# A change to a kernel

A Trainium2 kernel in raw Bass. Each change is traced through the code before it is run; then its result is given, and at the end why.

## The inputs

From the reference program:

~~~python
kernel_name = 'mk_decoder_preln_d4_seqx_r8_a0a6e4'
~~~

The reference program's inputs, by name, type and shape:

~~~text
x: float32 [16, 128, 128]
ctx_1024: float32 [16, 128, 128]
fside_SxS2_0: float32 [128, 128]
L0_attn_W_attn: float32 [128, 384]
L0_attn_W_proj: float32 [128, 128]
L0_xattn_ifgate_w: float32 [16, 384]
L0_xattn_ifgate_b: float32 [16]
L0_xattn_outnorm_w: float32 [128]
L0_ffn_w_gate: float32 [128, 8]
L0_ffn_w_noise: float32 [128, 8]
L0_ffn_Wd: float32 [8, 128, 64]
L0_ffn_bd: float32 [8, 64]
L0_ffn_Wu: float32 [8, 64, 128]
L0_ffn_bu: float32 [8, 128]
L1_attn_rotation_params: float32 [16, 8]
L1_attn_entangle_params: float32 [16, 8]
L1_xattn_ln_g: float32 [128]
L1_xattn_ln_b: float32 [128]
L1_xattn_cln_g: float32 [128]
L1_xattn_cln_b: float32 [128]
L1_xattn_Wq: float32 [128, 1024]
L1_xattn_Wkv: float32 [128, 128]
L1_xattn_Wo: float32 [1024, 128]
L1_xattn_Wff1: float32 [128, 1024]
L1_xattn_Wff2: float32 [512, 128]
L1_ffn_W1: float32 [512, 128]
L1_ffn_b1: float32 [512]
L1_ffn_W2: float32 [128, 512]
L1_ffn_b2: float32 [128]
L1_ffn_scale: float32 []
L2_attn_W_in: float32 [128, 512]
L2_attn_conv_w: float32 [256, 1, 4]
L2_attn_conv_b: float32 [256]
L2_attn_W_x: float32 [256, 96]
L2_attn_W_dt: float32 [64, 256]
L2_attn_b_dt: float32 [256]
L2_attn_A_log: float32 [256, 16]
L2_attn_D_param: float32 [256]
L2_attn_W_out: float32 [256, 128]
L2_xattn_W_q: float32 [128, 1024]
L2_xattn_W_k: float32 [128, 1024]
L2_xattn_W_v: float32 [128, 1024]
L2_xattn_W_out: float32 [1024, 128]
L2_xattn_b_out: float32 [128]
L2_ffn_w_gate: float32 [352, 128]
L2_ffn_w_up: float32 [352, 128]
L2_ffn_w_down: float32 [128, 352]
L3_attn_Wq: float32 [128, 512]
L3_attn_bq: float32 [512]
L3_attn_Wk: float32 [128, 512]
L3_attn_bk: float32 [512]
L3_attn_Wv: float32 [128, 512]
L3_attn_bv: float32 [512]
L3_attn_Wo: float32 [512, 128]
L3_attn_bo: float32 [128]
L3_attn_alpha: float32 [8, 64]
L3_attn_aug_param: float32 [1, 8, 64]
L3_attn_ln_scale: float32 [128]
L3_attn_ln_bias: float32 [128]
L3_xattn_w: float32 [1, 1, 128]
L3_xattn_u: float32 [1, 1, 128]
L3_ffn_gate_w: float32 [14, 128]
L3_ffn_w1: float32 [14, 128, 256]
L3_ffn_b1: float32 [14, 256]
L3_ffn_w2: float32 [14, 256, 128]
L3_ffn_b2: float32 [14, 128]
~~~

## The kernel

This version passes the check below. Parts that the changes do not touch are left out, as marked.

~~~python
from contextlib import ExitStack
import numpy as np
import concourse.bass as bass
from concourse import mybir
from concourse.alu_op_type import AluOpType as ALU
F32 = mybir.dt.float32
BF16 = mybir.dt.bfloat16
U32 = mybir.dt.uint32
I32 = mybir.dt.int32
ACT = mybir.ActivationFunctionType
AX = mybir.AxisListType
P = 128
NB = 16
D = 128
QUAD = 4
NQ = NB // QUAD
TOK = NB * P
QT = QUAD * P
FP4 = 16
FP4_LINKS = 8
# ... lines 21 to 34 stand in the diff
    "l2_ffn": dict(wg=(128, 384), wu=(128, 384), wd=(128, 352)),
    "l3_attn": dict(wq=(128, 512), wk=(128, 512), wv=(128, 512), bq=(128, 4), bk=(128, 4), bv=(128, 4),
                    wo=(128, 512), bo=(1, 128), alpha=(128, 4), aug=(128, 4), ln_scale=(128, 128),
                    ln_bias=(128, 128), heads=(128, 32)),
    "l3_rwkv": dict(w=(128, 1), u=(128, 1)),
    "l3_moe": dict(gate=(128, 14), w1=(128, 3584), b1=(128, 28), w2=(128, 3584), b2=(14, 128)),
}
EARLY = ("l0_attn", "l0_mlstm", "l0_moe", "l1_attn", "l1_xattn", "l1_ffn")
def spans(group):
    at, out = 0, {}
    for name, (rows, cols) in LAYOUT[group].items():
# ... lines 46 to 48 left out
def full(G, group, name):
    _, lo, hi = spans(group)[0][name]
    return G.pack[group][:, lo:hi]
def whole(x):
    return isinstance(x, int)
def after(eng, sem, value):
    if whole(value) and value <= 0:
        return
    eng.wait_ge(sem, value)
def heads4(ap):
    return ap.rearrange("p (h k) -> p h k", h=4)
def along(ap, shape):
    return ap.unsqueeze(len(ap.shape)).broadcast_to(shape)
def bodies(eng, body):
    body(0, 0)
    with eng.Fori(0, NB // 2 - 1) as i:
        body(i, 1)
        body(i, 2)
    body(0, NB - 1)
    body(0, NB)
class Scope:
    def __init__(self, nc, G, tag):
        self.nc, self.G, self.tag, self.stack, self.sems = nc, G, tag, ExitStack(), []
# ... lines 72 to 77 left out
    def sb(self, name, shape, dt=F32):
        return self.stack.enter_context(self.nc.sbuf_tensor(f"{self.tag}_{name}", shape, dt))
    def sem(self, name):
        handle = self.nc.alloc_semaphore(f"{self.tag}_{name}")
        self.sems.append(handle)
        return handle
    def block(self):
        return self.stack.enter_context(self.nc.Block())
def clear_spent(nc, G, sp, spent):
    numbers = sorted(handle.num for handle in spent)
    start = 0
    for n in range(1, len(numbers) + 1):
        if n == len(numbers) or numbers[n] != numbers[n - 1] + 1:
            sp.sem_clear(range(numbers[start], numbers[n - 1] + 1))
            start = n
    G.cleared += spent
class Link:
    def __init__(self, eng, sem, base=0):
        self.eng, self.sem, self.base, self.n = eng, sem, base, 0
    def __call__(self, ins):
        self.n += 1
        ins.then_inc(self.sem, 1)
        self.eng.wait_ge(self.sem, self.base + self.n)
    def note(self, ins):
        self.n += 1
        ins.then_inc(self.sem, 1)
    def catch(self):
        self.eng.wait_ge(self.sem, self.base + self.n)
def row_stats(nc, s, src, eps, twice=False):
    HALF = NB // 2
    st = s.sb("st", [P, NB, 2, 3])
    small = s.sb("small", [P, 4, NB])
# ... lines 110 to 114 left out
    own_pool = s.sem("rstd_own")
    own, ready, rstd, exponent = s.sem("stats_own"), s.sem("var_ready"), s.sem("rstd"), s.sem("exponent")
    def stats_of(dve, half):
# ... lines 118 to 122 left out
        both, apart, spread, apart2 = (small[:, n, bs] for n in range(4))
# ... lines 124 to 130 left out
        nc.vector.tensor_scalar(ve[:, bs], apart2, 1.0 / D, eps, ALU.mult, ALU.add).then_inc(ready, 1)
# ... lines 132 to 150 left out
def variances(nc, dve, own, done, G, bs, eps, twice):
    st, both, apart, spread = (G.st[:, bs], *(G.spread[:, n, bs] for n in range(3)))
    link = Link(dve, own)
    link.note(nc.vector.tensor_tensor(apart, st[:, :, 0, 1], st[:, :, 1, 1], ALU.subtract))
    link.note(nc.vector.tensor_tensor(both, st[:, :, 0, 1], st[:, :, 1, 1], ALU.add))
    link(nc.vector.tensor_tensor(spread, st[:, :, 0, 2], st[:, :, 1, 2], ALU.add))
    link.note(nc.vector.tensor_scalar(G.mean[:, bs], both, 0.5, None, ALU.mult))
    link(nc.vector.tensor_tensor(apart, apart, apart, ALU.mult))
    link(nc.vector.scalar_tensor_tensor(apart, apart, D / 4, spread, ALU.mult, ALU.add))
    if twice:
        link(nc.vector.tensor_scalar(G.var[:, bs], apart, 1.0 / D, None, ALU.mult))
    nc.vector.tensor_scalar(G.rs[:, bs], apart, 1.0 / D, eps, ALU.mult, ALU.add).then_inc(done, 1)
def scales(nc, pool, own, done, G, bs, eps, twice):
# ... lines 164 to 177 left out
class Ahead:
    def __init__(self, nc, G, s, first=NB - QUAD, twice=False, eps=1e-5):
        self.nc, self.G, self.first, self.twice, self.eps = nc, G, first, twice, eps
        self.seen, self.own, self.own_pool = s.sem("ahead_seen"), s.sem("ahead_own"), s.sem("ahead_own_pool")
        self.ready, self.scaled = s.sem("ahead_ready"), s.sem("ahead_scaled")
        self.applied = 0
        G.begun = self
    def stats(self, b):
        self.nc.vector.bn_stats(self.G.st[:, b, :, :].rearrange("p a c -> p (a c)"), self.G.x[:, b, :]).then_inc(self.seen, 1)
    def variances(self, dve):
        dve.wait_ge(self.seen, self.first)
        variances(self.nc, dve, self.own, self.ready, self.G, slice(0, self.first), self.eps, self.twice)
    def scales(self, pool):
        pool.wait_ge(self.ready, 1)
        scales(self.nc, pool, self.own_pool, self.scaled, self.G, slice(0, self.first), self.eps, self.twice)
    def apply(self, eng, ops, n):
        eng.wait_ge(self.scaled, 1)
        for b in range(self.applied, self.applied + n):
            normal(ops, self.G, b)
        self.applied += n
# ... lines 198 to 208 left out
        self.nc, self.G, self.first, self.applied, self.twice, self.eps = nc, G, begun.first, begun.applied, begun.twice, begun.eps
        self.own, self.own_pool, self.ready, self.scaled = (s.sem(n) for n in ("rest_own", "rest_own_pool", "rest_ready", "rest_scaled"))
        self.normed = s.sem("rest_normed0"), s.sem("rest_normed1")
        self.bs = slice(self.first, NB)
    def variances(self, dve):
        variances(self.nc, dve, self.own, self.ready, self.G, self.bs, self.eps, self.twice)
    def scales(self, pool):
        pool.wait_ge(self.ready, 1)
        scales(self.nc, pool, self.own_pool, self.scaled, self.G, self.bs, self.eps, self.twice)
# ... lines 218 to 231 left out
def layernorm(nc, G, tag, weights, src=None, outT=None, eps=1e-5, gT=None, bT=None, also=None, also_act=None,
              also_pool=None, fetch=None, more=(), twice=False):
# ... lines 234 to 236 left out
        src, begun, G.begun = (lambda b: G.x[:, b, :]), G.begun, None
    first, G.started = not G.started, True
    spent, G.spent = G.spent, []
    for handle in G.cleared:
        nc.release_semaphore(handle)
    G.cleared = []
# ... lines 243 to 248 left out
        block = s.block()
        @block.sync
        def _(sp):
            if fetch:
                for group in EARLY:
                    sp.wait_ge(G.loaded[group], 16)
                sp.dma_start(G.pack[fetch], G.aps[fetch]).then_inc(G.loaded[fetch], 16)
            clear_spent(nc, G, sp, spent)
            for group in (weights, *more) if weights else ():
                sp.wait_ge(G.loaded[group], 16)
# ... lines 259 to 283 left out
        def _(pool):
            if first:
                nc.gpsimd.memset(G.neg_half[:], -0.5)
            if begun is None:
                for half in range(2):
                    rstd_of(pool, half)
            else:
                rest.early(pool, nc.gpsimd, 1)
                rest.scales(pool)
                rest.late(pool, nc.gpsimd, 1)
            if also_pool:
                also_pool(pool)
        @block.tensor
        def _(pe):
            if first:
                pe.wait_ge(G.loaded["const"], 16)
            for q in range(NQ):
                if begun is None:
                    pe.wait_ge(normed, QUAD * (q + 1))
                else:
                    rest.wait_normed(pe, q)
                for j in range(QUAD):
                    mm = nc.tensor.transpose(G.ps[:, q, j * P:(j + 1) * P], G.xn[:, q * QUAD + j, :], G.c["ident"])
                mm.then_inc(turned, 1)
# ... lines 308 to 322 left out
        self.tag, self.kvT, self.w, self.proj, self.own_keys, self.b_out, self.bias = tag, kvT, w, proj, own_keys, b_out, bias
        self.ahead = ahead
# ... lines 325 to 327 left out
def wide_attention(nc, G, cfg):
    U, DV = 4, 64
# ... lines 330 to 336 left out
    with Scope(nc, G, cfg.tag) as s:
# ... lines 338 to 340 left out
        biased = s.sb("biased", [P, 2, 512]) if cfg.bias else None
# ... lines 342 to 352 left out
        ahead = Ahead(nc, G, s) if cfg.ahead else None
        T_BANK, O_BANK, RING = 4, 5, (6, 7)
        names = [name for name, *_ in cfg.proj]
        N_Q, N_K, N_V = 2, sum(n[0] == "k" for n in names), sum(n[0] in "v" or n == "kv" for n in names)
        block = s.block()
# ... lines 358 to 420 left out
                    mm = nc.tensor.transpose(G.ps[:, T_BANK, g * P:(g + 1) * P], probs[:, t % 4, g, :], G.c["ident"])
# ... lines 422 to 448 left out
                nc.tensor.matmul(G.ps[:, T_BANK, 0:P], G.c["ones_row"], cfg.b_out, start=True, stop=True).then_inc(b_made, 1)
# ... lines 450 to 574 left out
def narrow_attention(nc, G, tag, w=None, q_scale=None):
    H, DH, U, VP = 16, 8, 2, 32
# ... lines 577 to 583 left out
    with Scope(nc, G, tag) as s:
# ... lines 585 to 601 left out
        ahead = Ahead(nc, G, s, twice=not projected)
        DONE = OUT_LAG + U * ahead.first
        O_BANK, X_BANK = 6, 7
        Q, K, V, E = (slice(n * P, (n + 1) * P) for n in range(4))
        block = s.block()
# ... lines 607 to 643 left out
                    mm = nc.tensor.transpose(T_all[:, g * P:(g + 1) * P], probs[:, t % 4, g, :], G.c["ident"])
# ... lines 645 to 671 left out
                        mm = nc.tensor.transpose(G.ps[:, X_BANK, i * P:(i + 1) * P], oT[:, b % 2, i, :], G.c["ident"])
# ... lines 673 to 693 left out
            def take(b):
                act.wait_ge(p_made, b + 1)
                after(act, scored, U * (b - 1))
                after(act, k_ready, b - 1)
                nc.scalar.copy(k_sb[:, b % 2, :], G.ps[:, X_BANK, K])
                nc.scalar.activation(q_sb[:, b % 2, :], G.ps[:, X_BANK, Q], ACT.Copy, scale=SCALE).then_inc(q_set, 1)
                after(act, summed, U * (b - 3))
                nc.scalar.copy(v_sb[:, b % 4, :, 0:DH], by_head(G.ps[:, X_BANK, V], H)).then_inc(p_taken, 1)
# ... lines 702 to 746 left out
            def add(b):
                dve.wait_ge(out_made, b + 1)
                nc.vector.tensor_tensor(G.x[:, b, :], G.x[:, b, :], G.ps[:, X_BANK, E], ALU.add).then_inc(added, 1)
            def seen(b):
                dve.wait_ge(added, b + 1)
                ahead.stats(b)
                if b + 1 == ahead.first:
                    ahead.variances(dve)
# ... lines 755 to 785 left out
        def _(pool):
# ... lines 787 to 802 left out
            for t in range(STEPS + OUT_LAG + 1):
                b, s_ = at(t)
                if projected and 0 < t <= STEPS:
                    v = t - 1
                    pool.wait_ge(row_inverted, v + 1)
                    part = probs[:, v % 4, :, :]
# ... lines 809 to 818 left out
def l1_attn(nc, G):
    w = G.w["l1_attn"]
    with Scope(nc, G, "l1_attn_in") as s:
        q_scale = s.sb("q_scale", [P, 1])
        own = s.sem("own")
        def prepare(dve):
            nc.vector.scalar_tensor_tensor(q_scale[:], w["rot"], 8 ** -0.5, w["ent"], ALU.mult, ALU.mult).then_inc(own, 1)
        layernorm(nc, G, "l1_attn", "l1_attn", also=prepare)
        narrow_attention(nc, G, "l1_attn", q_scale=q_scale[:])
class Wkv:
    def __init__(self, nc, G, s):
        self.nc, self.G, self.w = nc, G, G.w["l3_rwkv"]
# ... lines 831 to 839 left out
        self.zeroed, self.exped, self.own, self.own_set, self.summed, self.den_set, self.num_set, self.inverted, self.used = (
            s.sem("wkv_" + n) for n in (
                "zeroed", "exped", "own", "own_set", "summed", "den_set", "num_set", "inverted", "used"))
    def exponentials(self, act):
        nc, G = self.nc, self.G
# ... lines 845 to 850 left out
        nc, G = self.nc, self.G
        for rows in (self.ek, self.ekv):
# ... lines 853 to 856 left out
    def prepare(self, pool):
        self.earlier_values(pool)
        self.decay(pool)
# ... lines 860 to 868 left out
    def scan(self, dve, q):
# ... lines 870 to 872 left out
        quad = slice(q * QUAD, (q + 1) * QUAD)
# ... lines 874 to 878 left out
        for out, n in ((self.num, 0), (self.den, 1)):
            ins = nc.vector.tensor_tensor(out[:], scans[n][:, :, 0:P], scans[n + 2][:, :, 2:2 + P], ALU.add)
        ins.then_inc(self.summed, 1)
    def add_own(self, pool, q):
        nc, quad = self.nc, slice(q * QUAD, (q + 1) * QUAD)
        pool.wait_ge(self.summed, q + 1)
        nc.gpsimd.tensor_tensor(self.den[:], self.den[:], self.cur[:, quad, :], ALU.add).then_inc(self.den_set, 1)
        pool.wait_ge(self.own_set, 1)
        nc.gpsimd.tensor_tensor(self.num[:], self.num[:], self.cur_v[:, quad, :], ALU.add).then_inc(self.num_set, 1)
# ... lines 888 to 895 left out
def l1_xattn(nc, G):
    w = G.w["l1_xattn"]
    with Scope(nc, G, "l1_xattn_in") as s:
        wkv = Wkv(nc, G, s)
        layernorm(nc, G, "l1_xattn", "l1_xattn", gT=w["ln_g"], bT=w["ln_b"], twice=True, also_act=wkv.exponentials,
                  also_pool=wkv.prepare)
# ... lines 902 to 905 left out
def swiglu(nc, G, w, wkv):
    CH = 4
    with Scope(nc, G, "swiglu") as s:
        gate = s.sb("gate", [P, 2, QT])
        hidden = s.sb("hidden", [P, CH, QT])
        made, gated, multiplied, out_made, added = (s.sem(n) for n in ("made", "gated", "multiplied", "out_made", "added"))
        ahead = Ahead(nc, G, s)
        block = s.block()
        @block.tensor
        def _(pe):
            def up(q, cs):
                for c in cs:
                    after(pe, multiplied, CH * q + c - 1)
                    for bank, chunk in ((2 * (c % 2), CH + c), (2 * (c % 2) + 1, c)):
                        mm = nc.tensor.matmul(G.ps[:, bank, :], w["wff1"][:, chunk * P:(chunk + 1) * P],
                                              G.xnT[:, bass.ds(q * QUAD, QUAD), :], start=True, stop=True)
                    mm.then_inc(made, 1)
            def down(q):
                pe.wait_ge(multiplied, CH * (q + 1))
                after(pe, added, q)
                for j in range(QUAD):
                    for c in range(CH):
                        mm = nc.tensor.matmul(G.ps[:, 4, j * P:(j + 1) * P], hidden[:, c, j * P:(j + 1) * P],
                                              w["wff2"][:, c * P:(c + 1) * P], start=c == 0, stop=c == CH - 1)
                mm.then_inc(out_made, 1)
# ... lines 931 to 938 left out
        def _(act):
            with act.Fori(0, NQ) as q:
                for c in range(CH):
                    act.wait_ge(made, CH * q + c + 1)
                    if c < 2:
                        act.wait_ge(multiplied, CH * q)
                    else:
                        act.wait_ge(multiplied, CH * q + c - 1)
                    nc.scalar.activation(gate[:, c % 2, :], G.ps[:, 2 * (c % 2), :], ACT.Silu).then_inc(gated, 1)
        @block.vector
        def _(dve):
            def body(q):
# ... lines 951 to 963 left out
                nc.vector.tensor_tensor(x, x, heads4(G.ps[:, 4, :]), ALU.add).then_inc(added, 1)
# ... lines 965 to 969 left out
                ahead.stats(b)
        @block.gpsimd
        def _(pool):
            wkv.own_values(pool)
            for q in range(NQ):
                wkv.add_own(pool, q)
                if q == NQ - 1:
                    ahead.scales(pool)
# ... lines 978 to 1103 stand in the diff
        bias = s.sb("bias", [P, 16, P])
        own = s.sem("own")
        def prepare(dve):
            for i in range(16):
                nc.vector.tensor_scalar(bias[:, i, :], w["bias"], 2.0 ** -(wide_head(i // 4, i % 4) + 1), None, ALU.mult)\
                  .then_inc(own, 1)
        layernorm(nc, G, "l2_xattn", "l2_xattn", also=prepare)
        wide_attention(nc, G, Wide(
            tag="l2_xattn", kvT=G.ctxT, own_keys=True,
# ... lines 1113 to 1137 left out
def l0_moe(nc, G):
    w = G.w["l0_moe"]
    E, CH = 8, 4
    layernorm(nc, G, "l0_moe", "l0_moe")
    with Scope(nc, G, "l0_moe") as s:
        logits = s.sb("logits", [P, NB, E])
        top8 = s.sb("top8", [P, NB, 8])
        work = s.sb("work", [P, 4, NB, E])
# ... lines 1146 to 1152 left out
        sel_e, bu = full(G, "const", "sel_e"), full(G, "l0_moe", "bu")
        (scored, own, padded, shifted, exped, gates_set, turned, gatesT_set, staged, made, relued, multiplied, out_made,
         added) = (s.sem(n) for n in ("scored", "own", "padded", "shifted", "exped", "gates_set", "turned", "gatesT_set",
                                      "staged", "made", "relued", "multiplied", "out_made", "added"))
        c_turned, c_stored = s.sem("c_turned"), s.sem("c_stored")
        C_BANK = (1, 2, 3, 1)
        ahead = Ahead(nc, G, s)
        block = s.block()
        @block.tensor
        def _(pe):
# ... lines 1163 to 1169 left out
                    mm = nc.tensor.transpose(G.ps[:, C_BANK[q], j * P:(j + 1) * P], G.wkv[:, q * QUAD + j, :], G.c["ident"])
# ... lines 1171 to 1173 left out
                mm = nc.tensor.transpose(G.ps[0:E, 4 + b // 4, (b % 4) * P:(b % 4 + 1) * P], gates[:, b, :], G.c["ident"])
            mm.then_inc(turned, 1)
            pe.wait_ge(gatesT_set, 1)
            with pe.Fori(0, NQ // 2) as i:
                for k in range(2):
# ... lines 1179 to 1191 left out
                    pe.wait_ge(staged, q + 1)
# ... lines 1193 to 1201 left out
        def _(act):
            def store_context(q):
                act.wait_ge(c_turned, q + 1)
                nc.scalar.activation(G.wkv[:, q * QUAD:(q + 1) * QUAD, :], heads4(G.ps[:, C_BANK[q], :]), ACT.Identity,
                                     bias=G.w["l1_xattn"]["cln_b"], scale=G.w["l1_xattn"]["cln_g"]).then_inc(c_stored, 1)
# ... lines 1207 to 1216 left out
            with act.Fori(0, NQ // 2) as i:
                for k in range(2):
                    q = 2 * i + k
                    for c in range(CH):
# ... lines 1221 to 1223 left out
                        nc.scalar.activation(hidden[:, c % 2, :], G.ps[:, 2 * (c % 2), :], ACT.Relu,
                                             bias=w["bd"][:, c:c + 1]).then_inc(relued, 1)
# ... lines 1226 to 1255 left out
        def _(pool):
            nc.gpsimd.memset(gatesT[:], 0.0).then_inc(padded, 1)
            nc.gpsimd.memset(gatesT_q[:], 0.0).then_inc(padded, 1)
            pool.wait_ge(gatesT_set, 1)
            with pool.Fori(0, NQ // 2) as i:
                for k in range(2):
                    q = 2 * i + k
                    pool.wait_ge(out_made, 2 * i)
                    nc.gpsimd.tensor_copy(gatesT_q[0:E, k, :].rearrange("p (b t) -> p b t", b=QUAD),
                                          gatesT[0:E, bass.ds(q * QUAD, QUAD), :]).then_inc(staged, 1)
            ahead.scales(pool)
def l0_mlstm(nc, G):
    w = G.w["l0_mlstm"]
    H, DH, CAP, EPS = 8, 16, 15.0, 5e-5
# ... lines 1270 to 1277 left out
        zeros = s.sb("zeros", [P, P])
# ... lines 1279 to 1314 left out
            nc.vector.tensor_scalar(bias15[:], w["bias"], 1.0 / CAP, None, ALU.mult)
# ... lines 1316 to 1319 left out
                link.note(nc.vector.tensor_scalar(minus[:, n, :], G.c["ident"][0:R3, 0:R3], -1.0, None, ALU.mult))
# ... lines 1321 to 1323 left out
            nc.vector.tensor_copy(thrice[:], G.c["ident"].rearrange("p (q k) -> p q k", q=NQ).unsqueeze(2)
                                  .broadcast_to([P, NQ, 3, 32]))
# ... lines 1326 to 1328 left out
        ahead = Ahead(nc, G, s, first=NB // 2)
        c_mean, c_rs, c_rstd, c_stats, c_scales = row_stats(nc, s, lambda b: context[:, b, :, :], 1e-5)
        E_BANK, S_BANK, O_BANK, R_BANK, G_BANK = (0, 1), (2, 3, 4, 5), 6, 7, (6, 7)
        block = s.block()
# ... lines 1333 to 1371 left out
            nc.tensor.transpose(G.ps[:, 6, 0:P], floor_row[:], G.c["ident"]).then_inc(cols_turned, 1)
# ... lines 1373 to 1406 left out
                    mm = nc.tensor.transpose(G.ps[:, R_BANK, at:at + P], o_sb[:, b % 2, g, :], G.c["ident"])
# ... lines 1408 to 1571 left out
def l2_mamba(nc, G):
    w = G.w["l2_mamba"]
    NS, TAPS = 16, 4
    M = 2 * NS
# ... lines 1576 to 1617 left out
        ahead = Ahead(nc, G, s)
        block = s.block()
# ... lines 1620 to 1686 left out
                nc.tensor.matmul(G.ps[:, SUM_BANK[half], :], G.c["ident"], hc[:, t % 4, half, :], start=False,
                                 stop=n == NS - 1).then_inc((sum0, sum1)[half], 1)
# ... lines 1689 to 1903 left out
            def add(q):
                dve.wait_ge(out_made, 2 * (q + 1))
                x = G.x[:, q * QUAD:(q + 1) * QUAD, :]
                nc.vector.tensor_tensor(x, x, bank4(OUT_BANK), ALU.add).then_inc(added, 1)
            for half in range(2):
                nc.vector.tensor_scalar(skip[:, half, :], G.c["ident"], w["d_skip"][:, half:half + 1], None, ALU.mult)
# ... lines 1910 to 1927 left out
                link.note(nc.vector.tensor_scalar(minus[:, n, :], G.c["ident"][0:3 * M, 0:3 * M], -1.0, None, ALU.mult))
# ... lines 1929 to 2000 left out
    scale, inverse = (m[:, 0:n] for m in small)
    blocks = lambda a: a.rearrange("p (n k) -> p n k", k=FP4)
    link(v.tensor_reduce(scale, src, AX.X, ALU.max, apply_absolute_value=True))
# ... lines 2004 to 2011 left out
def l2_ffn(nc, G):
    w = G.w["l2_ffn"]
    I = 352
    CH = [(0, 128), (128, 128), (256, 96)]
# ... lines 2016 to 2020 left out
        work = [s.sb(f"work{n}", [P, QUAD * I]) for n in range(2)]
        small = [s.sb(f"small{n}", [P, QUAD * I // FP4]) for n in range(2)]
# ... lines 2023 to 2031 left out
        ahead = Ahead(nc, G, s)
        block = s.block()
        blocks = lambda a: a.rearrange("p (n k) -> p n k", k=FP4)
# ... lines 2035 to 2072 left out
        def _(pool):
            ahead.scales(pool)
            ahead.apply(pool, nc.gpsimd, ahead.first)
# ... lines 2076 to 2088 left out
                    mm = nc.tensor.transpose(G.ps[:, 0, j * P:(j + 1) * P], xq[:, j, :], G.c["ident"])
# ... lines 2090 to 2155 left out
def l3_attn(nc, G):
    w = G.w["l3_attn"]
    H, DH, CH = 8, 64, 4
# ... lines 2159 to 2170 left out
        sel_e = full(G, "const", "sel_e")
# ... lines 2172 to 2178 left out
        small = s.sb("small", [P, 6, QUAD])
        both, apart, spread, mean, ve, rs = (small[:, n, :] for n in range(6))
# ... lines 2181 to 2187 left out
        ahead = Ahead(nc, G, s)
        Q_BANK, K_BANK, S_BANK, T_BANK, V_BANK, P_BANK, O_BANK = (0, 1), (2, 3), 4, 5, (6, 4), (7, 5), 3
        block = s.block()
# ... lines 2191 to 2208 left out
                    mm = nc.tensor.matmul(G.ps[:, O_BANK, j * P:(j + 1) * P], G.c["ones_row"], w["bo"], start=False, stop=True)
# ... lines 2210 to 2386 left out
        def _(pool):
            nc.gpsimd.memset(neg_half[:], -0.5).then_inc(exponent, 1)
            pool.wait_ge(exponent, 1)
            with pool.Fori(0, NQ) as q:
                pool.wait_ge(var_ready, q + 1)
                nc.gpsimd.tensor_tensor(rs, ve, neg_half[:], ALU.pow).then_inc(rstd, 1)
            ahead.scales(pool)
# ... lines 2394 to 2407 left out
            def seen(q):
                dve.wait_ge(added, q + 1)
                for b in range(QUAD * q, QUAD * (q + 1)):
                    ahead.stats(b)
                if QUAD * (q + 1) == ahead.first:
                    ahead.variances(dve)
# ... lines 2414 to 2426 left out
        def _(pool):
            rest.scales(pool)
            for q in range(NQ):
                quad = slice(q * QUAD, (q + 1) * QUAD)
                pool.wait_ge(gated, q + 1)
                nc.gpsimd.tensor_tensor(G.x[:, quad, :], G.x[:, quad, :], r[:, quad, :], ALU.add).then_inc(added, 1)
            ahead.scales(pool)
        @block.tensor
        def _(pe):
            for q in range(NQ):
                for j in range(QUAD):
                    mm = nc.tensor.transpose(G.ps[:, q, j * P:(j + 1) * P], G.wkv[:, q * QUAD + j, :], G.c["ident"])
                mm.then_inc(turned, 1)
        @block.scalar
        def _(act):
            for b in range(NB):
                if b in (0, LATE):
                    act.wait_ge(shifted, 1 if b == 0 else 2)
                nc.scalar.activation(r[:, b, :], G.x[:, b, :], ACT.Sigmoid, bias=shift[:, b:b + 1], scale=G.rs[:, b:b + 1])\
                  .then_inc(r_set, 1)
def l3_moe(nc, G):
    w = G.w["l3_moe"]
    E, CH = 14, 2
    layernorm(nc, G, "l3_moe", "l3_moe")
    with Scope(nc, G, "l3_moe") as s:
# ... lines 2452 to 2513 left out
        def _(pool):
            pool.wait_ge(gatesT_set, 1)
            with pool.Fori(0, NQ) as q:
                pool.wait_ge(bias_made, q)
                nc.gpsimd.tensor_copy(gates_one[:], gatesT[:, bass.ds(q * QUAD, QUAD), :]).then_inc(gated_copied, 1)
        @block.scalar
        def _(act):
# ... lines 2521 to 2525 left out
            with act.Fori(0, NQ) as q:
                for e in range(E):
                    act.wait_ge(h_made, E * q + e + 1)
                    act.wait_ge(y_made, E * q + max(e - 1, 0))
                    for c in range(CH):
                        ins = nc.scalar.activation(hidden[:, e % 2, c, :], G.ps[:, 2 * (e % 2) + c, :], ACT.Gelu,
                                                   bias=w["b1"][:, e * CH + c:e * CH + c + 1])
                    ins.then_inc(gelued, 1)
        @block.vector
        def _(dve):
# ... lines 2536 to 2552 left out
            with dve.Fori(0, NQ) as q:
# ... lines 2554 to 2561 left out
                quad = bass.ds(q * QUAD, QUAD)
                dve.wait_ge(summed, QUAD * E * (q + 1))
                dve.wait_ge(bias_made, q + 1)
                nc.vector.tensor_tensor(G.xn[:, quad, :], G.xn[:, quad, :], heads4(G.ps[:, 6, :]), ALU.add).then_inc(biased, 1)
                dve.wait_ge(biased, q + 1)
# ... lines 2567 to 2569 left out
                nc.vector.tensor_tensor(G.x[:, quad, :], G.x[:, quad, :], G.xn[:, quad, :], ALU.add).then_inc(added, 1)
def load(nc, G, aps):
    @G.first.sync
    def _(sp):
        half = NB // 2
        for n in range(2):
            sp.dma_start(G.x[:, n * half:(n + 1) * half, :], aps["x"][:, n * half:(n + 1) * half, :])\
              .then_inc(G.loaded[f"x{n}"], 16)
        for group in LAYOUT:
            if group == "l3_moe":
                continue
            sp.dma_start(G.pack[group], aps[group]).then_inc(G.loaded[group], 16)
            if group == "l0_attn":
                sp.dma_start(G.ctxT[:], aps["ctxT"]).then_inc(G.loaded["ctxT"], 16)
                sp.dma_start(G.ctx1, aps["ctx1"]).then_inc(G.loaded["ctx1"], 16)
def small_constants(nc, G, dve):
    dve.wait_ge(G.loaded["const"], 16)
# ... lines 2587 to 2591 left out
def store(nc, G, out):
    with Scope(nc, G, "store") as s:
        stored = s.sem("stored")
        block = s.block()
        @block.sync
        def _(sp):
            sp.dma_start(out, G.x[:]).then_inc(stored, 16)
            sp.wait_ge(stored, 16)
# ... lines 2600 to 2604 left out
def program(nc, aps, out, sublayers=None):
    stack = ExitStack()
    with stack:
        G = State()
        def sb(name, shape, dt=F32):
            return stack.enter_context(nc.sbuf_tensor(name, shape, dt))
# ... lines 2611 to 2626 left out
        for name in ("x0", "x1", "ctxT", "ctx1", *LAYOUT):
            G.loaded[name] = stack.enter_context(nc.semaphore(f"loaded_{name}"))
# ... lines 2629 to 2648 left out
        store(nc, G, out)
def constants():
    t = np.arange(P)
    n_values = 256 - 16 + 1
    values = 1.0 - np.power(np.linspace(0.0, 1.0, n_values, dtype=np.float32), np.float32(1.0 / np.e))
    values = np.concatenate([np.ones(15, np.float32), values.astype(np.float32)])
    back = t[:, None] - t[None, :]
    decay = np.where(back >= 0, values[np.clip(back, 0, P - 1)], 0.0)
    later = np.where(back >= 0, 0.0, NEG)
# ... lines 2658 to 2667 stand in the diff
def by_feature(v, rows=P):
    return v.reshape(-1, rows).T
def heads_of_64(w):
    return w.reshape(-1, 2, 2, 4, 64).transpose(0, 1, 3, 2, 4).reshape(-1, 1024)
def rows_of_64(w):
    return by_rows(w.reshape(2, 2, 4, 64, -1).transpose(0, 2, 1, 3, 4).reshape(1024, -1))
def rows_in_quadrants(w):
    spread = np.zeros((4, 4, 32, w.shape[1]))
# ... lines 2676 to 2679 left out
def laid_out(a):
# ... lines 2681 to 2684 left out
    L["l0_mlstm"] = dict(wg=by_rows(gates.T), bias=np.tile(a["L0_xattn_ifgate_b"].reshape(2, 8), (1, NB)).T,
                         gain=np.broadcast_to(a["L0_xattn_outnorm_w"], (P, D)))
    L["l0_moe"] = dict(wg=a["L0_ffn_w_gate"], wd=a["L0_ffn_Wd"].transpose(1, 0, 2).reshape(D, 512),
                       bd=by_feature(a["L0_ffn_bd"]), wu=by_rows(a["L0_ffn_Wu"].reshape(512, D)), bu=a["L0_ffn_bu"])
    L["l1_attn"] = dict(rot=a["L1_attn_rotation_params"].reshape(D, 1), ent=a["L1_attn_entangle_params"].reshape(D, 1))
    wkv = a["L1_xattn_Wkv"]
    L["l1_xattn"] = dict(ln_g=by_feature(a["L1_xattn_ln_g"]), ln_b=by_feature(a["L1_xattn_ln_b"]),
                         cln_g=by_feature(a["L1_xattn_cln_g"]), cln_b=by_feature(a["L1_xattn_cln_b"]),
# ... lines 2693 to 2699 stand in the diff
                         w_dt=np.concatenate([np.zeros_like(a["L2_attn_W_dt"]), a["L2_attn_W_dt"]]),
                         b_dt=by_feature(a["L2_attn_b_dt"]), a_log=by_rows(a["L2_attn_A_log"]),
                         d_skip=by_feature(a["L2_attn_D_param"]), w_out=by_rows(a["L2_attn_W_out"]))
    L["l2_xattn"] = dict(wq=heads_of_64(a["L2_xattn_W_q"]), wk=heads_of_64(a["L2_xattn_W_k"]), wv=a["L2_xattn_W_v"],
                         wo=rows_of_64(a["L2_xattn_W_out"]), b_out=a["L2_xattn_b_out"][None, :], bias=a["fside_SxS2_0"])
    rows352 = lambda m: by_rows(np.concatenate([m, np.zeros((384 - 352, D), m.dtype)]))
    L["l2_ffn"] = dict(wg=rows352(a["L2_ffn_w_gate"]), wu=rows352(a["L2_ffn_w_up"]), wd=a["L2_ffn_w_down"])
    heads = np.zeros((P, 4, 8))
# ... lines 2708 to 2715 left out
    L["l3_moe"] = dict(gate=a["L3_ffn_gate_w"].T, w1=a["L3_ffn_w1"].transpose(1, 0, 2).reshape(D, -1),
                       b1=by_feature(a["L3_ffn_b1"]), w2=by_rows(a["L3_ffn_w2"].reshape(-1, D)), b2=a["L3_ffn_b2"])
# ... lines 2718 to 2744 left out
~~~

## The check

Each version is built for the chip and then run in the instruction-level simulator with its race detector on. The run must end, and the outputs must be finite and agree with the reference within bounds. A version can fail by a data race, a semaphore race, a deadlock, NaN or inf, wrong values, a read of memory that it has not written, or a refusal by the build. The simulator fills memory that was never written with NaN and refuses most reads of bytes that still belong to an earlier tile.

## Change 1, to the kernel above

~~~diff
--- before.py
+++ after.py
@@ -21,14 +21,14 @@
 NEG = -1.0e30
 LAYOUT = {
     "const": dict(ident=(128, 128), mask_qk=(128, 128), mask_kq=(128, 128), decay=(128, 128),
-                  heads=(128, 16), heads16=(128, 8), sel_e=(8, 512), pairs=(128, 8), rows3=(128, 32), pair16=(128, 2)),
+                  heads=(128, 16), heads16=(128, 8), sel_e=(8, 512), low=(128, 56), rows3=(128, 32), pair16=(128, 2)),
     "l0_attn": dict(wq=(128, 128), wk=(128, 128), wv=(128, 128), wo=(128, 512)),
     "l0_mlstm": dict(wg=(128, 48), bias=(128, 2), gain=(128, 128)),
     "l0_moe": dict(wg=(128, 8), wd=(128, 512), bd=(128, 4), wu=(128, 512), bu=(8, 128)),
     "l1_attn": dict(rot=(128, 1), ent=(128, 1)),
     "l1_xattn": dict(ln_g=(128, 1), ln_b=(128, 1), cln_g=(128, 1), cln_b=(128, 1), wq=(128, 1024), wkk=(128, 128),
                      wv=(128, 64), wo=(128, 1024), wff1=(128, 1024), wff2=(128, 512)),
-    "l1_ffn": dict(w1=(128, 512), b1=(128, 4), w2=(128, 512), b2=(1, 128), scale=(128, 1)),
+    "l1_ffn": dict(w1=(128, 512), b1=(128, 4), w2=(128, 512), b2=(128, 128), scale=(128, 1)),
     "l2_mamba": dict(w_in=(128, 512), conv_w=(128, 8), conv_b=(128, 2), w_x=(128, 256), w_bc=(128, 192), w_dt=(128, 256),
                      b_dt=(128, 2), a_log=(128, 32), d_skip=(128, 2), w_out=(128, 256)),
     "l2_xattn": dict(wq=(128, 1024), wk=(128, 1024), wv=(128, 1024), wo=(128, 1024), b_out=(1, 128), bias=(128, 128)),
@@ -978,126 +978,156 @@
                 wkv.divide(pool, q)
 def l1_ffn(nc, G):
     w = G.w["l1_ffn"]
-    K = 32
-    layernorm(nc, G, "l1_ffn", "l1_ffn")
+    CH = ROWS = 4
+    DIAG, FOURS, OWN, QUARTER = (G.c["low"][:, lo:hi] for lo, hi in ((0, 4), (4, 8), (8, 24), (24, 56)))
     with Scope(nc, G, "l1_ffn") as s:
-        moved = s.sb("moved", [K, NB, D])
-        odd = s.sb("odd", [P, 2, D])
-        even1 = s.sb("even1", [P, 2, 512])
-        even2 = s.sb("even2", [P, 2, 512])
-        w1 = s.sb("w1", [P, 2, 512])
-        w2 = s.sb("w2", [P, 2, 512])
-        hT = s.sb("hT", [P, 2, 512])
-        zeroed, padded, shifted, staged, low1, low2, w1_set, w2_set, h_made, gelued, out_made, added = (
-            s.sem(n) for n in ("zeroed", "padded", "shifted", "staged", "low1", "low2", "w1_set", "w2_set", "h_made", "gelued",
-                               "out_made", "added"))
+        odd_at = s.sb("odd_at", [P, NB, ROWS, 32])
+        even_at = s.sb("even_at", [P, NB, 32])
+        near = s.sb("near", [P, QUAD, P])
+        even = s.sb("even", [P, P])
+        even_rows = s.sb("even_rows", [P, 2, QUAD, P])
+        z = s.sb("z", [P, P])
+        hT = s.sb("hT", [P, 2, CH, QT])
+        cleared, placed, biased, prepared, near_set, even_set, rows_set, h_made, gelued, z_made, z_set, out_made, added = (
+            s.sem(n) for n in ("cleared", "placed", "biased", "prepared", "near_set", "even_set", "rows_set", "h_made", "gelued",
+                               "z_made", "z_set", "out_made", "added"))
         n_blocks = spans("l2_ffn")[1] // FP4
-        work = [s.sb(f"work{n}", [P, n_blocks * FP4]) for n in range(2)]
-        small = [s.sb(f"small{n}", [P, n_blocks]) for n in range(2)]
+        part = n_blocks // 2
+        work = [s.sb(f"work{n}", [P, part * FP4]) for n in range(2)]
+        small = [s.sb(f"small{n}", [P, part]) for n in range(2)]
         fp4_own, w_rounded = s.sem("fp4_own"), s.sem("w_rounded")
+        def clear(pool):
+            nc.gpsimd.memset(odd_at[:], 0.0).then_inc(cleared, 1)
+            nc.gpsimd.memset(even_at[:], 0.0).then_inc(cleared, 1)
+        layernorm(nc, G, "l1_ffn", "l1_ffn", also_pool=clear)
         ahead = Ahead(nc, G, s)
+        OUT = 4, 7
+        near_ps, (even_ps, rows_ps, z_ps) = G.ps[:, 5, :], (G.ps[:, 6, n * P:(n + 1) * P] for n in range(3))
         block = s.block()
-        @block.sync
-        def _(sp):
-            sp.dma_start(moved[1:K, :, :], G.xn[0:K - 1, :, :]).then_inc(shifted, 16)
         @block.gpsimd
         def _(pool):
-            nc.gpsimd.memset(moved[0:1, :, :], 0.0).then_inc(zeroed, 1)
-            pool.wait_ge(zeroed, 1)
-            pool.wait_ge(shifted, 16)
-            pool.wait_ge(padded, 3)
-            def body(i, k):
-                b, slot = 2 * i + k, k % 2
-                if whole(b) and b >= NB:
-                    return
-                after(pool, low2, b - 1)
-                nc.gpsimd.tensor_copy(odd[0:K, slot, :], G.xn[0:K, b, :])
-                nc.gpsimd.tensor_tensor(even1[0:K, slot, :].rearrange("p (i a) -> p i a", i=4),
-                                        moved[:, b, :].unsqueeze(1).broadcast_to([K, 4, D]),
-                                        along(G.c["pairs"][0:K, 0:4], [K, 4, D]), ALU.mult)
-                nc.gpsimd.tensor_tensor(
-                    even2[0:K, slot, :].rearrange("k (r i p) -> k r i p", r=4, i=4),
-                    moved[:, b, :].rearrange("k (p r) -> k r p", r=4).unsqueeze(2).broadcast_to([K, 4, 4, 32]),
-                    along(G.c["pairs"][0:K, 4:8], [K, 4, 32]).unsqueeze(1).broadcast_to([K, 4, 4, 32]),
-                    ALU.mult).then_inc(staged, 1)
-            for b in range(NB):
-                body(0, b)
-                if b == NB - 2:
-                    ahead.scales(pool)
+            pool.wait_ge(cleared, 2)
+            for q in range(NQ):
+                quad = slice(q * QUAD, (q + 1) * QUAD)
+                nc.gpsimd.tensor_tensor(even_at[:, quad, 0:16].rearrange("p b (i r) -> p b i r", r=ROWS),
+                                        along(G.xnT[:, quad, 9:16:2], [P, QUAD, 4, ROWS]),
+                                        FOURS.unsqueeze(1).unsqueeze(1).broadcast_to([P, QUAD, 4, ROWS]), ALU.mult).then_inc(placed, 1)
+                for r in range(ROWS):
+                    ins = nc.gpsimd.tensor_copy(odd_at[:, quad, r, r:r + 13:4], G.xnT[:, quad, 10:17:2])
+                ins.then_inc(placed, 1)
+                x = G.x[:, quad, :]
+                nc.gpsimd.tensor_tensor(x, x, w["b2"].unsqueeze(1).broadcast_to([P, QUAD, P]), ALU.add).then_inc(biased, 1)
+            ahead.scales(pool)
+            ahead.apply(pool, nc.gpsimd, 4)
         @block.tensor
         def _(pe):
-            def body(i, k):
-                b, slot = 2 * i + k, k % 2
-                now, before = not whole(b) or b < NB, not whole(b) or b > 0
-                if now:
-                    pe.wait_ge(staged, b + 1)
-                    after(pe, w1_set, b)
-                    nc.tensor.matmul(G.ps[:, 0, :], odd[:, slot, :], even1[:, slot, :], start=True, stop=True)\
-                      .then_inc(low1, 1)
-                    after(pe, w2_set, b)
-                    nc.tensor.matmul(G.ps[:, 1, :], odd[:, slot, :], even2[:, slot, :], start=True, stop=True)\
-                      .then_inc(low2, 1)
-                if before:
-                    pe.wait_ge(gelued, b)
-                    after(pe, added, b - 1)
-                    for c in range(4):
-                        nc.tensor.matmul(G.ps[:, 4, 0:P], hT[:, 1 - slot, c * P:(c + 1) * P],
-                                         w2[:, 1 - slot, c * P:(c + 1) * P], start=c == 0, stop=False)
-                    nc.tensor.matmul(G.ps[:, 4, 0:P], G.c["ones_row"], w["b2"], start=False, stop=True).then_inc(out_made, 1)
-                if now:
-                    pe.wait_ge(w1_set, b + 1)
-                    after(pe, gelued, b - 1)
-                    for c in range(4):
-                        mm = nc.tensor.matmul(G.ps[:, 2 + slot, c * P:(c + 1) * P], w1[:, slot, c * P:(c + 1) * P],
-                                              G.xnT[:, b, :], start=True, stop=True)
-                    mm.then_inc(h_made, 1)
-            bodies(pe, body)
+            def prepare(q):
+                pe.wait_ge(placed, 2 * q + 1)
+                after(pe, near_set, q)
+                after(pe, even_set, q)
+                after(pe, rows_set, q)
+                quad = slice(q * QUAD, (q + 1) * QUAD)
+                for c in range(CH):
+                    nc.tensor.matmul(near_ps[32 * c:32 * c + QUAD, :], G.xnT[:, quad, 2 + 2 * c], G.xnT[:, quad, :], start=True, stop=True)
+                for c in range(CH):
+                    nc.tensor.matmul(even_ps[32 * c:32 * c + QUAD, :], G.xnT[:, quad, 1 + 2 * c], G.c["ident"], start=True, stop=True)
+                for j in range(QUAD):
+                    mm = nc.tensor.matmul(rows_ps[32 * j:32 * j + 32, :], even_at[:, q * QUAD + j, :],
+                                          QUARTER.unsqueeze(1).broadcast_to([P, 4, 32]), start=True, stop=True)
+                mm.then_inc(prepared, 1)
+            def up(q):
+                for c in range(CH):
+                    after(pe, gelued, CH * (q - 1) + c + 1)
+                    nc.tensor.matmul(G.ps[:, c, :], w["w1"][:, c * P:(c + 1) * P], G.xnT[:, q * QUAD:(q + 1) * QUAD, :],
+                                     start=True, stop=False, skip_group_check=True)
+                pe.wait_ge(near_set, q + 1)
+                pe.wait_ge(even_set, q + 1)
+                for c in range(CH):
+                    rows = slice(32 * c, 32 * c + QUAD)
+                    mm = nc.tensor.matmul(G.ps[:, c, :], even[rows, :], near[rows, :, :], start=False, stop=True, skip_group_check=True)
+                mm.then_inc(h_made, 1)
+            def down(q):
+                out = G.ps[:, OUT[q % 2], :]
+                pe.wait_ge(placed, 2 * q + 2)
+                after(pe, z_set, q)
+                pe.wait_ge(rows_set, min(q + 2, NQ))
+                for r in range(ROWS):
+                    pe.wait_ge(gelued, CH * q + r + 1)
+                    for j in range(QUAD):
+                        rows = slice(32 * j, 32 * j + 32)
+                        mm = nc.tensor.matmul(z_ps[rows, :], odd_at[:, QUAD * q + j, r, :], hT[:, q % 2, r, j * P:(j + 1) * P],
+                                              start=r == 0, stop=r == ROWS - 1, skip_group_check=True)
+                mm.then_inc(z_made, 1)
+                after(pe, added, q - 1)
+                for j in range(QUAD):
+                    for c in range(CH):
+                        nc.tensor.matmul(out[:, j * P:(j + 1) * P], hT[:, q % 2, c, j * P:(j + 1) * P], w["w2"][:, c * P:(c + 1) * P],
+                                         start=j == 0 and c == 0, stop=False, skip_group_check=True)
+                pe.wait_ge(z_set, q + 1)
+                pe.wait_ge(rows_set, q + 1)
+                mm = nc.tensor.matmul(out, z[:], even_rows[:, q % 2, :, :], start=False, stop=True, skip_group_check=True)
+                mm.then_inc(out_made, 1)
+            prepare(0)
+            up(0)
+            prepare(1)
+            for q in range(NQ):
+                if q + 1 < NQ:
+                    up(q + 1)
+                down(q)
+                if q + 2 < NQ:
+                    prepare(q + 2)
         @block.vector
         def _(dve):
-            def body(i, k):
-                b, slot = 2 * i + k, k % 2
-                now, before = not whole(b) or b < NB, not whole(b) or b > 0
-                if now:
-                    dve.wait_ge(low1, b + 1)
-                    after(dve, h_made, b - 1)
-                    nc.vector.scalar_tensor_tensor(w1[:, slot, :], G.ps[:, 0, :], w["scale"], w["w1"], ALU.mult,
-                                                   ALU.add).then_inc(w1_set, 1)
-                    dve.wait_ge(low2, b + 1)
-                    after(dve, out_made, b - 1)
-                    nc.vector.scalar_tensor_tensor(w2[:, slot, :], G.ps[:, 1, :], w["scale"], w["w2"], ALU.mult,
-                                                   ALU.add).then_inc(w2_set, 1)
-                if before:
-                    if b == NB:
-                        ahead.apply(dve, nc.vector, QUAD)
-                    dve.wait_ge(out_made, b)
-                    nc.vector.tensor_tensor(G.x[:, b - 1, :], G.x[:, b - 1, :], G.ps[:, 4, 0:P], ALU.add)\
-                      .then_inc(added, 1)
-                    dve.wait_ge(added, b)
-                    ahead.stats(b - 1)
-                    if b == ahead.first:
-                        ahead.variances(dve)
-                    if b in (NB - 2, NB - 1):
-                        ahead.apply(dve, nc.vector, QUAD)
-            for rows in (odd, even1, even2):
-                nc.vector.memset(rows[:], 0.0).then_inc(padded, 1)
-            dve.wait_ge(G.loaded["l2_ffn"], 16)
             blocks = G.pack["l2_ffn"].rearrange("p (n k) -> p n k", k=FP4)
-            fp4(nc, Link(dve, fp4_own), blocks, blocks, work, small, w_rounded)
-            for b in range(NB + 1):
-                body(0, b)
+            def take(q):
+                dve.wait_ge(prepared, q + 1)
+                after(dve, h_made, q)
+                nc.vector.tensor_tensor(near[:], heads4(near_ps), along(DIAG, [P, QUAD, P]), ALU.mult).then_inc(near_set, 1)
+                nc.vector.tensor_scalar(even[:], even_ps, w["scale"], None, ALU.mult).then_inc(even_set, 1)
+                after(dve, out_made, q - 1)
+                nc.vector.tensor_tensor(even_rows[:, q % 2, :, :].rearrange("p j (i m) -> p j i m", i=4),
+                                        rows_ps.rearrange("p (i m) -> p i m", i=4).unsqueeze(1).broadcast_to([P, QUAD, 4, 32]),
+                                        along(OWN.rearrange("p (j i) -> p j i", j=QUAD), [P, QUAD, 4, 32]), ALU.mult).then_inc(rows_set, 1)
+            def take_z(q):
+                dve.wait_ge(z_made, q + 1)
+                after(dve, out_made, q)
+                nc.vector.tensor_scalar(z[:], z_ps, w["scale"], None, ALU.mult).then_inc(z_set, 1)
+            def add(q):
+                dve.wait_ge(out_made, q + 1)
+                dve.wait_ge(biased, q + 1)
+                x = G.x[:, q * QUAD:(q + 1) * QUAD, :]
+                nc.vector.tensor_tensor(x, x, heads4(G.ps[:, OUT[q % 2], :]), ALU.add).then_inc(added, 1)
+            def seen(q):
+                dve.wait_ge(added, q + 1)
+                for b in range(QUAD * q, QUAD * (q + 1)):
+                    ahead.stats(b)
+                if QUAD * (q + 1) == ahead.first:
+                    ahead.variances(dve)
+            take(0)
+            take(1)
+            for q in range(NQ):
+                take_z(q)
+                if q > 0:
+                    seen(q - 1)
+                if q < 2:
+                    if q == 0:
+                        dve.wait_ge(G.loaded["l2_ffn"], 16)
+                    some = blocks[:, q * part:(q + 1) * part, :]
+                    fp4(nc, Link(dve, fp4_own, FP4_LINKS * q), some, some, work, small, w_rounded)
+                    dve.wait_ge(w_rounded, q + 1)
+                if q == NQ - 1:
+                    ahead.apply(dve, nc.vector, 5)
+                add(q)
+                if q + 2 < NQ:
+                    take(q + 2)
+            seen(NQ - 1)
         @block.scalar
         def _(act):
-            def body(i, k):
-                b, slot = 2 * i + k, k % 2
-                if whole(b) and b >= NB:
-                    return
-                act.wait_ge(h_made, b + 1)
-                after(act, out_made, b - 1)
-                for c in range(4):
-                    ins = nc.scalar.activation(hT[:, slot, c * P:(c + 1) * P], G.ps[:, 2 + slot, c * P:(c + 1) * P],
-                                               ACT.Gelu, bias=w["b1"][:, c:c + 1])
-                ins.then_inc(gelued, 1)
-            bodies(act, body)
+            for q in range(NQ):
+                act.wait_ge(h_made, q + 1)
+                after(act, out_made, q - 1)
+                for c in range(CH):
+                    nc.scalar.activation(hT[:, q % 2, c, :], G.ps[:, c, :], ACT.Gelu, bias=w["b1"][:, c:c + 1]).then_inc(gelued, 1)
 def l2_xattn(nc, G):
     w = G.w["l2_xattn"]
     with Scope(nc, G, "l2_xattn_in") as s:
@@ -2658,10 +2688,13 @@
     heads = np.repeat(np.eye(16), 8, axis=0)
     heads16 = np.repeat(np.eye(8), 16, axis=0) / 4.0
     sel_e = np.repeat(np.eye(8), 64, axis=1)
-    pairs = np.zeros((P, 8))
-    pairs[2 + 2 * np.arange(8), np.arange(8)] = 1.0
+    row = t % 32
+    diag = row[:, None] == np.arange(4)
+    fours = t[:, None] % 4 == np.arange(4)
+    own = (t[:, None] // 32 * 4 + row[:, None] // 4 == np.arange(16)) & (row[:, None] < 16)
+    quarter = t[:, None] // 4 == np.arange(32)
     return dict(ident=np.eye(P), mask_qk=later, mask_kq=later.T, decay=decay.T, heads=heads, heads16=heads16, sel_e=sel_e,
-                pairs=pairs, rows3=np.tile(np.eye(32), (4, 1)) * (np.arange(P)[:, None] < 96), pair16=np.tile(np.repeat(np.eye(2), 16, axis=0), (4, 1)) / 4.0)
+                low=np.concatenate([diag, fours, own, quarter], axis=1), rows3=np.tile(np.eye(32), (4, 1)) * (np.arange(P)[:, None] < 96), pair16=np.tile(np.repeat(np.eye(2), 16, axis=0), (4, 1)) / 4.0)
 def by_rows(w, rows=P):
     n = w.shape[0] // rows
     return w.reshape(n, rows, -1).transpose(1, 0, 2).reshape(rows, -1)
@@ -2693,7 +2726,7 @@
                          wq=heads_of_64(a["L1_xattn_Wq"]), wkk=np.tile(wkv[:, :64], (1, 2)), wv=wkv[:, 64:],
                          wo=rows_of_64(a["L1_xattn_Wo"]), wff1=a["L1_xattn_Wff1"], wff2=by_rows(a["L1_xattn_Wff2"]))
     L["l1_ffn"] = dict(w1=a["L1_ffn_W1"].T, b1=by_feature(a["L1_ffn_b1"]), w2=by_rows(a["L1_ffn_W2"].T),
-                       b2=a["L1_ffn_b2"][None, :], scale=np.broadcast_to(a["L1_ffn_scale"], (P, 1)))
+                       b2=np.broadcast_to(a["L1_ffn_b2"], (P, D)), scale=np.broadcast_to(a["L1_ffn_scale"], (P, 1)))
     L["l2_mamba"] = dict(w_in=a["L2_attn_W_in"], conv_w=by_rows(a["L2_attn_conv_w"].reshape(2 * P, 4)),
                          conv_b=by_feature(a["L2_attn_conv_b"]), w_x=by_rows(bc_first(a["L2_attn_W_x"])),
                          w_bc=by_rows(np.tile(a["L2_attn_W_x"][:, 64:], (1, 3))),
~~~

### Trace

1. Hunks in order.
 - Layout: `pairs` (8 columns) becomes `low` (56 columns), and `b2` grows from 1 row to 128.
 - `l1_ffn` body: new SBUF buffers `odd_at`, `even_at`, `near`, `even`, `even_rows`, `z`, a larger `hT`, and halved `work`/`small`. There are thirteen semaphores besides the fp4 pair. `layernorm` moves inside the scope with `also_pool=clear`. PSUM banks are 0-3 (hidden), 5 (`near_ps`), 6 (`even_ps`, `rows_ps`, `z_ps`) and 4/7 (output).
 - Constants: builds `low`.
 - Inputs: `b2` is broadcast to 128 rows.

2. Constants. `diag` is 4 columns, `fours` 4, `own` 16, `quarter` 32, so 56. The slices (0,4), (4,8), (8,24), (24,56) match. `pairs` has no remaining printed user. How `G.c` is filled stands in omitted lines.

3. Algebra of the first weight. The old `w1` added scale * xn[2+2i, m] * xn[1+2i, a] to chunk i, so h gains scale * xn[1+2c, a] * (xn[2+2c]·xn[t]). The new code puts xn[2+2c]·xn[t] at row 32c+j of `near_ps`, and `even_ps` row 32c+j holds token 1+2c. `DIAG` keeps only j'=j. The K=4 product over `rows` gives the same term.

4. Algebra of the second weight. `odd_at[:, quad, r, r:r + 13:4]` is indices r, r+4, r+8, r+12: four, matching tokens 10, 12, 14, 16. So z row 32j+4i+r is the sum over m of xn[10+2i, m] hT[m, r, t]. `even_at` at 4i+r holds token 9+2i where f%4==r, and `QUARTER` folds f//4, giving xn[9+2i, 4m+r]. `OWN` keeps column 4j+i for row 32j+4i+r. The old term had xn[9+2i, 4p+r] in chunk r, column (i,p). They are equal. Unused rows 16..31 of each quadrant are zero through both memsets.

5. Are unwritten PSUM rows read? `heads4(near_ps)` and `even_ps` cover 128 partitions while the matmuls write 4 of each 32. The other rows hold earlier sublayers' values. Banks 5 and 6 were used earlier (`S_BANK` 2-5 and `O_BANK` 6 of the mLSTM, the attention ring), though the exact extents are omitted. Only `even[rows, :]` and `near[rows, :, :]` with rows 32c..32c+3 are consumed, so stale finite values do not reach an output. A never-written row would matter, and the printed lines do not suggest one.

6. Written bits. In bank 6 `prepare` uses `start=True` on `even_ps` and `rows_ps`. The z group opens at r==0 once per quadrant 32j and runs to r==3 with no other bank 6 matmul between, since PE keeps program order. Cleared bits do not clear data, so nothing is lost. In the output bank only `j == 0 and c == 0` starts. Later columns find clear bits and overwrite, then accumulate, and the final 512-column product adds everywhere. In banks 0-3 the full-width start is followed by one accumulate.

7. Row and column tiles. Row tile c in `up` writes bank c alone, so two row tiles never share a bank. `z_ps` and `rows_ps` use different column tiles of one bank, which the Trainium skill's tensor engine and PSUM pages permit. Start 96 is among the legal starts.

8. Bank collisions, PE against DVE. Before `prepare(1)` PE waits near_set, even_set, rows_set >= 1. Before z in `down(0)` it waits rows_set >= 2, so take(1) has finished bank 6. Before `prepare(2)` PE has passed z_set >= 1, so z was read. For q=3, rows_set >= min(5,4)=4. Bank 5 is rewritten only after near_set. Output bank 4 at q=2 waits added >= 1, bank 7 at q=3 waits added >= 2. All are ordered.

9. PE against ACT: `up(1)` chunk c waits gelued >= c+1, `up(3)` waits 8+c+1. ACT writes hT slot q%2 after out_made >= q-1, meaning down(q-2) finished. Closed.

10. SBUF reuse. `near` and `even` in take(q) wait h_made >= q. `even_rows` slot q%2 waits out_made >= q-1. `z` waits out_made >= q. Each names the last reader.

11. Could it deadlock? DVE order: take 0, take 1, take_z 0, fp4, add 0, take 2, take_z 1, seen 0, fp4, add 1, take 3, take_z 2, seen 1, add 2, take_z 3, seen 2, apply, add 3, seen 3. PE: prepare 0, up 0, prepare 1, up 1, down 0, prepare 2, up 2, down 1, prepare 3, up 3, down 2, down 3.
 - take(1) needs prepared 2 and h_made 1, both available.
 - down(0)'s tail needs z_set 1, which needs only z_made 1.
 - take(2) needs prepared 3 after down(0), available. up(2) needs near_set 3, given after add(0), which needs out_made 1.
 - down(2) needs rows_set 4 from take(3), which follows add(1) and prepare(3).
 - ACT q=3 waits out_made 2, given.
 No cycle appears.

12. Pool. `placed` rises by two per quad: `prepare(q)` needs 2q+1, `down(q)` needs 2q+2, and only the last of four copies increments. All four work on each core's own partitions in order, so the last completion covers the others. `cleared` is waited at 2. `biased` orders the in-place add on G.x before DVE's add.

13. `ahead`. variances run in seen(2), as 4*3 equals first=12. Pool then scales and applies blocks 0-3. DVE's apply, traced later, takes 4-8 after `scaled`. `self.applied` ends at 9 of 12, and the rest is passed by `begun.applied`. How it splits three blocks is omitted. G.xn is no longer read here, so early writes are harmless. `Ahead` is made after `layernorm`, so the previous `G.begun` is consumed properly.

14. fp4: 1120/16 = 70 blocks, part 35, nothing dropped. The second call uses base 8 and waits w_rounded first. It matches `FP4_LINKS` only if fp4 makes eight links, and that body is mostly omitted, though the constant exists for this.

15. Operands. Each DVE instruction has one PSUM input, Pool touches none, and patterns have at most three free dimensions. [32,128] against a [P,4,32] moving operand follows the form of existing 512-column matmuls. Space: new buffers are 8192+2048+2048+512+4096+512+16384+4480+280 = 38552 bytes against about 39200 before. `layernorm` now overlaps them.

16. Weighing: no fault was found. The riskiest new access is z's write to bank 6 beside DVE's reads of `rows_ps`, closed by `pe.wait_ge(rows_set, min(q + 2, NQ))`. Residual risk lies in stale PSUM rows, fp4's link count and the uneven `applied`. The forecast is a pass.

Verdict before the run: it passes the check (chance of passing: 79 in 100).

### Result

The version passed the check. It also gave the right result on a Trainium2 chip.

## Why change 1 passed

A near version failed with a data race:

~~~text
PsumBankConflict: PSUM bank conflict (core 0): PE WRITE(ps) and the earlier DVE READ(ps) both use PSUM bank 6, partitions 0-31, and nothing orders them: the earlier instruction is DVE instruction #1077 and engine PE is only synchronized with DVE instructions through #1076.
Prior Instruction I-9755 : DVE TensorTensor out=[dt.float32@l1_ffn_even_rows_set+512:[[1024, 128], [1, 512]]] in=[dt.float32@ps_set+3200:[[4096, 128], [0, 4], [1, 128]], dt.float32@w_const_set+1056:[[1138, 128], [1, 16], [0, 32]]] op=AluOpType.mult  update:S[l1_ffn_rows_set]++1
[cut]
~~~

From that version to this one:

~~~diff
--- before.py
+++ after.py
@@ -1051,4 +1051,5 @@
                 pe.wait_ge(placed, 2 * q + 2)
                 after(pe, z_set, q)
+                pe.wait_ge(rows_set, min(q + 2, NQ))
                 for r in range(ROWS):
                     pe.wait_ge(gelued, CH * q + r + 1)
@@ -1062,5 +1063,5 @@
                     for c in range(CH):
                         nc.tensor.matmul(out[:, j * P:(j + 1) * P], hT[:, q % 2, c, j * P:(j + 1) * P], w["w2"][:, c * P:(c + 1) * P],
-                                         start=c == 0, stop=False, skip_group_check=True)
+                                         start=j == 0 and c == 0, stop=False, skip_group_check=True)
                 pe.wait_ge(z_set, q + 1)
                 pe.wait_ge(rows_set, q + 1)
~~~

Bank 6 is where it could break most easily: it holds `even_ps`, `rows_ps` and `z_ps`. PE writes `z_ps` in `down(q)` while DVE may still be reading `rows_ps` in `take(q + 1)`. The bank conflict in the message comes from the bank and partitions, not from overlapping bytes. The Trainium skill's PSUM page says likewise that disjoint columns of one bank and quadrant still collide.

In the near version, of the three signals of `take(q + 1)`, `up(q + 1)` had waited only for `near_set` and `even_set`. The read after those, the `rows_set` TensorTensor, was uncovered. The message fits: its input `ps_set+3200` is `rows_ps` (bank 6 starts at 3072, plus 128), its output is slot 1 of `even_rows`, and PE is synchronized only through #1076 while the read is #1077. The pair is likely take(1) against the first z matmul of `down(0)`; the PE line is cut. `pe.wait_ge(rows_set, min(q + 2, NQ))` orders it: 2 at q=0, 4 at q=2 and q=3.

The second differing line is a separate fault that the message does not show. `start=c == 0` clears the bank's written bits at each j, so the last 512-column product would overwrite columns 0 to 383 instead of adding. That is from the PSUM page and not run. `start=j == 0 and c == 0` keeps the bits.

The trace in hindsight. The forecast was right. Step 8 decided it, with step 6 closing the output-bank start flag.

Step 7 is false in "`z_ps` and `rows_ps` use different column tiles": both are written through the same four, at 0, 32, 64 and 96, and differ in columns of the bank. Step 15 is false in "[32,128] against a [P,4,32] moving operand" with the form of "512-column matmuls": the stationary `even_at` slice is [128, 32] and the product has 128 columns.

The sums of 38552 bytes and 70 blocks recount correctly. Steps 5, 13 and 14 rested on left-out lines (earlier bank use, the rest of the apply, fp4's link count); the pass settles them for this version.

To carry over. When several small PSUM results share one bank and quadrant, check that each new matmul into it waits for the last read of every result there, not only of those it consumes; and check that, in each quadrant, only the first matmul of an output later extended across the whole bank carries the start flag.
